# A change to a kernel

A Trainium2 kernel in raw Bass. Each change is traced through the code before it is run; then its result is given, and at the end why.

## The inputs

The reference program's inputs, by name, type and shape:

~~~text
L0_attn_x: float32 [32, 256, 128]
L0_attn_Wqkv: float32 [384, 128]
L0_attn_bqkv: float32 [384]
L0_attn_Wproj: float32 [128, 128]
L0_attn_bproj: float32 [128]
L0_ffn_w_router: float32 [128, 8]
L0_ffn_wi: float32 [8, 128, 512]
L0_ffn_wo: float32 [8, 512, 128]
~~~

## The kernel

This version passes the check below. Parts that the changes do not touch are left out, as marked.

~~~python
from contextlib import ExitStack
import numpy as np
import concourse.bass as bass
from concourse import mybir
F32 = mybir.dt.float32
F16 = mybir.dt.float16
I32 = mybir.dt.int32
ALU = mybir.AluOpType
ACT = mybir.ActivationFunctionType
AX = mybir.AxisListType.X
P = 128
B, T, D, H = 32, 256, 128, 16
DH = D // H
NTOK = B * T
TILES = NTOK // P
PAIRS = B // 2
PT = 2 * T
TP = PT // P
G = 4
HG = H // G
TERMS = 3
KR_ROWS = TERMS * HG * DH
M_ROWS = KR_ROWS + HG
CH = 32
NCH = T // CH
NE, CAP, FF = 8, 64, 512
NGRP = 8
SLOTS = NE * NGRP * CAP
ROW = D + 4
XROW = ROW + 2
COPIES = 4
EPS = 1e-5
SCALE = float(DH) ** -0.5
MSCALE = 256.0
BIG = 32768.0
DUMP = NGRP * CAP
NOWHERE = 1.0e6
def constants():
# ... lines 39 to 41 left out
    rt = np.tile(rope.T, (H, 1))
# ... lines 43 to 48 left out
    f["order"] = np.tile(8.0 - np.arange(NE), (P, TILES))
    f["grp"] = np.tile(np.arange(TILES) // (TILES // NGRP) * CAP, (P, 1))
    f["tok"] = rows[:, None] + P * np.arange(TILES)[None, :]
    f["dump"] = NTOK + rows[:, None] + P * np.arange(DUMP // P)[None, :]
    f["slot_e"] = np.tile(np.arange(SLOTS // P) // (SLOTS // P // NE), (P, 1))
# ... lines 54 to 62 left out
    before = (rows[:, None] < rows[None, :]).astype(np.float16)
    q, r = np.arange(CH), np.arange(CH)
    kmask = np.where(q[None, :] > r[:, None], -BIG, 0.0)
    return {
# ... lines 67 to 70 left out
        "kmask": np.tile(kmask, (1, G * PT // CH)).astype(np.float16),
        "qhot": np.tile(np.eye(CH) * BIG, (1, G * NCH * HG)).astype(np.float16),
        "kones": np.stack([np.where(np.arange(HG)[:, None] == hh, MSCALE, 0.0) * np.ones((1, G * PT)) for hh in range(HG)]).astype(np.float16),
    }, at
def sweep(eng, body, start, loop_from, loop_to, end):
    for n in range(start, loop_from):
        body(n, n % 2, n // 2)
    with eng.Fori(0, (loop_to - loop_from) // 2) as it:
        for k in range(2):
            n0 = loop_from + k
            body(it * 2 + n0, n0 % 2, it + n0 // 2)
    for n in range(loop_to, end):
        body(n, n % 2, n // 2)
def within(n, lo, hi):
    return lo <= n < hi if isinstance(n, int) else True
def need(eng, sem, value):
    if not isinstance(value, int) or value > 0:
        eng.wait_ge(sem, value)
def hold(eng, sem, value, seen):
    if not isinstance(value, int):
        eng.wait_ge(sem, value)
        eng.sem_inc(seen, 1)
    elif value > 0:
        eng.wait_ge(sem, value)
def pair_of(view, n):
    return view[n] if isinstance(n, int) else view[bass.ds(n, 1)].rearrange("a p t d -> p (a t) d")
def attend_and_mix(nc, a, at):
    ctx = ExitStack()
    with ctx:
        def sb(name, shape, dt=F32):
            return ctx.enter_context(nc.sbuf_tensor(name, shape, dt))
        def sem(name):
            return ctx.enter_context(nc.semaphore(name))
        def sem2(name):
            return [sem(f"{name}{i}") for i in range(2)]
        qk_dram = nc.dram_tensor("qk_parts", (PAIRS, 4, P, PT), F16, kind="Internal").ap()
        m_dram = nc.dram_tensor("maxima", (2, 2, P, CH), F16, kind="Internal").ap()
        slot_dram = nc.dram_tensor("slot_rows", (SLOTS, ROW), F32, kind="Internal").ap()
        acc_dram = nc.dram_tensor("sum_rows", (NTOK + DUMP, D), F32, kind="Internal").ap()
        cf = sb("cf_sb", [P, a["cf"].shape[1]])
        def const(name):
            return cf[:, at[name][0]:at[name][1]]
        before = sb("before_sb", [P, P], F16)
        ones16 = sb("ones16", [P, P], F16)
# ... lines 115 to 123 left out
        b_all = sb("b_all", [P, D])
        xd = sb("xd", [P, TILES, XROW])
# ... lines 126 to 138 left out
        x_res = [shared[:, 6 * PT + PT * i:6 * PT + PT * (i + 1)].rearrange("p (t d) -> p t d", t=TP) for i in range(2)]
# ... lines 140 to 153 left out
        stage = [sb(f"stage{i}", [P, TP, XROW]) for i in range(2)]
        lg = sb("lg", [P, TILES, NE])
        PS = ctx.enter_context(nc.psum_tensor("PS", [P, 8 * 512], F32))
        def bank(k, n=1):
            return PS[:, 512 * k:512 * (k + n)]
# ... lines 159 to 163 left out
        xt_ps = sem("xt_ps"); xt_done = sem("xt_done")
# ... lines 165 to 168 left out
        r_dve = sem("route_dve"); r_exp = sem("route_exp"); r_hot = sem("route_hot"); r_ps = sem("route_ps")
        r_kept = sem("route_kept"); r_beside = sem("route_beside"); r_pool = sem("route_pool")
        routed = sem("routed")
# ... lines 172 to 174 left out
        xres_in = sem2("xres_in"); xres_done = sem("xres_done")
# ... lines 176 to 187 left out
        SPE = SLOTS // NE // P
# ... lines 189 to 198 left out
        def wide(t):
            return t.rearrange("p (t e) -> p t e", e=NE)
        def each(t):
            return t[:, :, None].to_broadcast([P, TILES, NE])
        e_lg, tmp = [x_in[k][:].rearrange("p t d -> p (t d)") for k in range(2)]
        hot32 = [xn[k][:].rearrange("p t d -> p (t d)") for k in range(2)]
        hot16 = [lg[:].bitcast(F16).rearrange("p t e -> p (t e)")[:, PT * k:PT * k + PT] for k in range(2)]
        queued = [xt[k][:] for k in range(2)]
        tile_room = [parts[k][:].bitcast(F32).rearrange("p j t -> p (j t)") for k in range(2)]
        ahead_in_tile = [tile_room[k][:, 0:PT] for k in range(2)]
        tile_total = [tile_room[k][:, PT:2 * PT] for k in range(2)]
        total, top0, top1, rank0, rank1, place, pos, over = [zero_tile[:, TILES * k:TILES * k + TILES] for k in range(8)]
        top, rank = [top0, top1], [rank0, rank1]
        block = ctx.enter_context(nc.Block())
        def task_view(t):
            b_, c = divmod(t, NCH)
            i = NCH - 1 - c // 2 if c % 2 == 0 else NCH // 2 - 1 - c // 2
            if i >= NCH // 2:
                return b_, i, bank(3, 2).rearrange("p (g t) -> p g t", g=G)
            return b_, i, bank(5).rearrange("p (g t) -> p g t", g=G)
        @block.sync
        def _(sp):
# ... lines 221 to 237 left out
            def norm(n, u, h):
                if within(n, 1, PAIRS - 1):
                    need(sp, xn_done, n * TP)
                    sp.dma_start(x_in[1 - u][:], pair_of(x_v, n + 1)).then_inc(x_loaded[1 - u], 16)
                if within(n, 0, PAIRS):
                    fill = slot_fill[:, None, :].to_broadcast([P, SLOTS // P // PAIRS, ROW])
                    sp.dma_start(pair_of(slot_v, n), fill).then_inc(s_slot0, 16)
                if within(n, 1, PAIRS + 1):
                    v = 1 - u
                    sp.wait_ge(xn_done, n * TP)
                    sp.dma_start(xd[:, bass.ds(n * TP - TP, TP), 0:D], xn[v][:]).then_inc(xd_copied[v], 16)
                if within(n, 3, PAIRS + 3):
                    v = 1 - u
                    sp.wait_ge(low_done, 2 * (n - 2))
                    sp.dma_start(qk_dram[bass.ds(n - 3, 1)].rearrange("a x p t -> p (a x) t"),
                                 parts[v][:]).then_inc(parts_stored[v], 16)
# ... lines 254 to 264 left out
            def part_rows(pair, part):
                return qk_dram[pair, part].rearrange("(g r) t -> r g t", g=G) if isinstance(pair, int) else \
                    qk_dram[bass.ds(pair, 1), part].rearrange("a (g r) t -> r (a g) t", g=G)
            Q_HI, Q_LO, K_HI, K_LO = range(4)
            def load_max_operands(n, v):
                for term, part in enumerate((Q_HI, Q_HI, Q_LO)):
                    sp.dma_start(qb[v][32 * term:32 * term + 32], part_rows(n, part)).then_inc(qb_loaded[v], 16)
                for term, part in enumerate((K_HI, K_LO, K_HI)):
                    sp.dma_start(kr[v][32 * term:32 * term + 32], part_rows(n, part)).then_inc(kr_loaded[v], 16)
            def load_main_operands(n, v):
                for term, part in enumerate((Q_HI, Q_HI, Q_LO)):
                    sp.dma_start(qm[v][32 * term:32 * term + 32], part_rows(n, part)).then_inc(qm_loaded[v], 16)
                for term, part in enumerate((K_HI, K_LO, K_HI)):
                    for hh in range(HG):
                        r0 = 32 * term + DH * hh
                        src = part_rows(n, part)[DH * hh:DH * hh + DH]
                        sp.dma_start(kp[v][hh][r0:r0 + DH], src).then_inc(kp_loaded[v], 16)
            sp.wait_ge(parts_stored[0], 16)
            sp.wait_ge(s_init, 16 * 12)
            load_max_operands(0, 0)
            for n in range(15, PAIRS + 3):
                norm(n, n % 2, n // 2)
            sp.wait_ge(parts_stored[0], 16 * PAIRS // 2)
            sp.wait_ge(parts_stored[1], 16 * PAIRS // 2)
            def attend(n, u, h):
                w = 1 - u
                if within(n, -1, PAIRS - 1):
                    need(sp, s1_ps, 8 * n)
                    load_main_operands(n + 1, w)
                if within(n, -1, PAIRS - 2):
                    hold(sp, qbd_done, 8 * (n + 1), seen_sp)
                    hold(sp, mx_ps, 16 * (n + 1), seen_sp)
                    load_max_operands(n + 2, u)
                if within(n, 0, PAIRS):
                    if isinstance(n, int) and n == 0:
                        sp.wait_ge(routed, 1)
                    need(sp, scattered[u], 128 * h)
                    sp.dma_start(stage[u][:], xd[:, bass.ds(n * TP, TP), :]).then_inc(stage_in[u], 16)
                    need(sp, sum_stored[u], 16 * h)
                    sp.dma_start(x_res[u], pair_of(x_v, n)).then_inc(xres_in[u], 16)
                if within(n, -1, PAIRS - 1):
                    for b_ in range(2):
                        sp.wait_ge(mt_done, 2 * (n + 1) + b_ + 1)
                        sp.dma_start(m_dram[w, b_], mxt[:, b_, :]).then_inc(m_out[b_], 16)
                        sp.wait_ge(m_out[b_], 16 * (n + 2))
                        sp.dma_start(qm[w][KR_ROWS:M_ROWS, :, b_ * T:(b_ + 1) * T],
                                     m_dram[w, b_].rearrange("(r g i) q -> r g (i q)", r=HG, g=G)).then_inc(m_in[b_], 16)
                if within(n, 1, PAIRS + 1):
                    sp.wait_ge(res_done, 2 * n)
                    sp.dma_start(pair_of(acc_v, n - 1), x_res[w]).then_inc(sum_stored[w], 16)
            sweep(sp, attend, -1, 1, 13, 17)
            def expert(e):
                u = e % 2
                if e == 0:
                    sp.wait_ge(scattered[0], 128 * PAIRS // 2)
                    sp.wait_ge(scattered[1], 128 * PAIRS // 2)
                    sp.wait_ge(res_done, 2 * PAIRS)
                if e >= 2:
                    sp.wait_ge(eo_ps, e - 1)
                    sp.wait_ge(eo_done, e - 1)
                sp.dma_start(sl[u][:, :, 0:ROW], slot_dram[e * SPE * P:(e + 1) * SPE * P, :]
                             .rearrange("(t p) d -> p t d", p=P)).then_inc(sl_in[u], 16)
                sp.dma_start(wi[u], a["wi"][e]).then_inc(we_in[u], 16)
                sp.dma_start(wo[u].rearrange("p (c d) -> p c d", c=FF // P), a["wo"][e].rearrange("(c p) d -> p c d", p=P)).then_inc(we_in[u], 16)
# ... lines 329 to 337 left out
        def _(pe):
# ... lines 339 to 344 left out
            def norm(n, u, h):
                w = 1 - u
                if within(n, 1, PAIRS + 1):
                    pe.wait_ge(xt_done, n)
                    need(pe, v_kept, 2 * (n - 1))
                    need(pe, lg_kept, 2 * (n - 1))
                    for t in range(TP):
                        c = t % 2 * (D + NE)
                        ins = nc.tensor.matmul(bank(4 + t // 2)[:, c:c + D + NE], xt[w][:, P * t:P * t + P], w_vr[:],
                                               start=True, stop=True)
                        if t % 2:
                            ins.then_inc(v_ps, 1)
                    for j in range(2):
                        need(pe, rot_done, 4 * (n - 2) + j + 1)
                        nc.tensor.matmul(bank(j), w_qk[:, j, :], xt[w][:], start=True, stop=True).then_inc(proj_ps, 1)
                if within(n, 0, PAIRS):
                    pe.wait_ge(xn_done, TP * (n + 1))
                    need(pe, xt_done, n - 1)
                    for t in range(TP):
                        ins = nc.tensor.transpose(bank(6 + u)[:, P * t:P * t + P], xn[u][:, t, :], ident)
                    ins.then_inc(xt_ps, 1)
                if within(n, 1, PAIRS + 1):
                    for j in range(2, 4):
                        need(pe, rot_done, 4 * (n - 2) + j + 1)
                        nc.tensor.matmul(bank(j), w_qk[:, j, :], xt[w][:], start=True, stop=True).then_inc(proj_ps, 1)
            sweep(pe, norm, 0, 2, 16, 17)
            pe.wait_ge(rot_done, 4 * PAIRS)
            pe.wait_ge(r_hot, 2)
            for k in range(2):
                nc.tensor.matmul(bank(k), before[:], hot16[k], start=True, stop=True)
                nc.tensor.matmul(bank(2 + k), ones16[:], hot16[k], start=True, stop=True).then_inc(r_ps, 1)
            pe.wait_ge(s_init, 16 * 12)
            pe.wait_ge(r_kept, 4)
            def max_task(n, v, t, loads):
                b_, i, view = task_view(t)
                if t % NCH == 0:
                    pe.wait_ge(qbd_done, 8 * n + 4 * (b_ + 1))
                if t == 0:
                    pe.wait_ge(kr_loaded[v], 48 * loads)
                need(pe, mx_done, 16 * n + t - 1)
                for g in range(G):
                    if i:
                        nc.tensor.matmul(view[:, g, 0:CH * i], qbd[b_][0:KR_ROWS, g, i].rearrange("p h q -> p (h q)"),
                                         kr[v][0:KR_ROWS, g, b_ * T:b_ * T + CH * i], start=True, stop=True)
                    ins = nc.tensor.matmul(view[:, g, CH * i:CH * i + CH], qbd[b_][:, g, i].rearrange("p h q -> p (h q)"),
                                           kr[v][:, g, b_ * T + CH * i:b_ * T + CH * i + CH], start=True, stop=True)
                ins.then_inc(mx_ps, 1)
            def attend(n, u, h):
                w = 1 - u
                loads = h + 1 if u == 0 else h + 2
                main, ahead, behind = within(n, 0, PAIRS), within(n, -1, PAIRS - 1), within(n, 1, PAIRS + 1)
                for k in range(2 * G):
                    b_, g = divmod(k, G)
                    if main:
                        if k == 0:
                            pe.wait_ge(qm_loaded[u], 48 * (h + 1))
                            pe.wait_ge(kp_loaded[u], 192 * (h + 1))
# ... lines 402 to 447 left out
                    if (k == 0 and behind) or (k > 0 and main):
# ... lines 449 to 451 left out
                        pe.wait_ge(p0_exp, m + 1)
                        pe.wait_ge(p1_exp, m + 1)
                        if pg == 0:
                            pe.wait_ge(vp_done[pb], 4 * (n + 1))
# ... lines 456 to 461 left out
                                ins = nc.tensor.matmul(dst, vp[pb][:, j, G * pg + hh, :], src, start=(pg == 0 and j == 0),
                                                       stop=(pg >= 2 and j == 1), skip_group_check=True)
                        ins.then_inc(pv_unit, 1)
            sweep(pe, attend, -1, 1, 13, 17)
            for e in range(NE):
                u = e % 2
                pe.wait_ge(sl_in[u], 16 * (e // 2 + 1))
                if e == 0:
                    pe.wait_ge(res_done, 2 * PAIRS)
                need(pe, st_done, e)
                for t in range(SPE):
# ... lines 473 to 488 left out
        def _(act):
            def norm(n, u, h):
                if within(n, 0, PAIRS):
                    act.wait_ge(mv_done, TP * (n + 1))
                    need(act, rstd_done, n)
                    if isinstance(n, int) and n == 0:
                        act.wait_ge(s_cf, 16)
                    nc.scalar.activation(dev[:], mv[:, :, 1], ACT.Sqrt, bias=const("eps")).then_inc(dev_done, 1)
                if within(n, 1, PAIRS + 1):
                    for s in range(2):
                        act.wait_ge(v_ps, 2 * (n - 1) + s + 1)
                        src = bank(4 + s)[:, 0:2 * (D + NE)].rearrange("p (t c) -> p t c", t=2)[:, :, 0:D]
                        nc.scalar.copy(v_all[:, bass.ds(n * TP - TP + 2 * s, 2), :], src).then_inc(v_kept, 1)
                if within(n, 0, PAIRS):
                    act.wait_ge(shift_done, n + 1)
                    if within(n, 2, 99):
                        need(act, xt_ps, n - 1)
                        act.wait_ge(xd_copied[u], 16 * h)
                    for t in range(TP):
                        nc.scalar.activation(xn[u][:, t, :], x_in[u][:, t, :], ACT.Identity, bias=shift[:, t:t + 1],
                                             scale=rstd[:, t:t + 1]).then_inc(xn_done, 1)
                    act.wait_ge(xt_ps, n + 1)
                    need(act, v_ps, 2 * (n - 1))
                    need(act, proj_ps, 4 * (n - 1))
                    nc.scalar.copy(xt[u][:], bank(6 + u)).then_inc(xt_done, 1)
                if within(n, 2, PAIRS + 2):
                    for s in range(2):
                        act.wait_ge(sum_done, 2 * (n - 2) + s + 1)
                        need(act, parts_stored[u], 16 * (h - 1) if True else 0) if within(n, 4, 99) else None
                        nc.scalar.copy(parts[u][:, 2 * s, :], rot[u][:, 2 * s, :]).then_inc(high_done, 1)
            for n in range(2):
                norm(n, n % 2, n // 2)
# ... lines 521 to 524 left out
                norm(it * 2 + 5, 1, it + 2)
            for n in range(16, 18):
                norm(n, n % 2, n // 2)
            act.wait_ge(r_dve, 2)
            nc.scalar.activation(e_lg, e_lg, ACT.Exp).then_inc(r_exp, 1)
            for k in range(2):
                act.wait_ge(parts_stored[k], 16 * PAIRS // 2)
            act.wait_ge(r_ps, 2)
            for k in range(2):
                nc.scalar.copy(tile_total[k], bank(2 + k)).then_inc(r_kept, 1)
                nc.scalar.copy(ahead_in_tile[k], bank(k)).then_inc(r_kept, 1)
            act.wait_ge(low_done, 2 * PAIRS)
            def spread_v(n, b_, j):
                src = v_all[:, bass.ds(n * TP + 2 * b_ + j, 1), :].rearrange("p a (g h d) -> p (a g) h d", g=G, h=HG)
                for g in range(G):
                    off = 9 * g if g < 3 else 0
                    ins = nc.scalar.copy(vp[b_][:, j, G * g:G * g + HG, off:off + DH], src[:, g])
                    if g % 2:
                        ins.then_inc(vp_done[b_], 1)
            def attend(n, u, h):
                main, behind = within(n, 0, PAIRS), within(n, 1, PAIRS + 1)
                if isinstance(n, int) and n == -1:
                    act.wait_ge(s_vones, 1)
                    spread_v(0, 0, 0)
                    spread_v(0, 0, 1)
                for k in range(2 * G):
                    q = k % 2
                    if main:
                        m = 8 * n + k
                        act.wait_ge(s0_ps, m + 1)
                        need(act, pv_unit, m - 1)
                        nc.scalar.activation(p0[q].rearrange("p h t -> p (h t)"), bank(0, 2), ACT.Exp, scale=SCALE).then_inc(p0_exp, 1)
                        act.wait_ge(s1_ps, m + 1)
                        nc.scalar.activation(p1[q].rearrange("p h t -> p (h t)"), bank(2), ACT.Exp, scale=SCALE).then_inc(p1_exp, 1)
                    if (k == 0 and behind) or (k == 4 and main):
                        done = 2 * n - 1 if k < 4 else 2 * n
                        act.wait_ge(pv_unit, 8 * n if k == 0 else 8 * n + 4)
                        need(act, ytr_ps, done)
                        nc.scalar.copy(y_u[:].rearrange("p s t -> p (s t)"), bank(6)).then_inc(yu_done, 1)
                    if k in (1, 2) and main:
                        if k == 1:
                            need(act, pv_unit, 8 * n)
                        spread_v(n, 1, k - 1)
                    if k in (5, 6) and within(n, 0, PAIRS - 1):
                        if k == 5:
                            act.wait_ge(pv_unit, 8 * n + 4)
                        spread_v(n + 1, 0, k - 5)
                    if (k == 2 and behind) or (k == 6 and main):
                        done = 2 * n - 1 if k < 4 else 2 * n
                        act.wait_ge(yt_ps, done + 1)
                        need(act, out_ps, done)
                        nc.scalar.copy(y_t[:], bank(7)[:, 0:T]).then_inc(yt_done, 1)
            sweep(act, attend, -1, 1, 13, 17)
            for e in range(NE):
                u = e % 2
                act.wait_ge(st_ps, e + 1)
                need(act, h_ps, 4 * (e - 1))
                nc.scalar.copy(s_t[u][:], bank(7)).then_inc(st_done, 1)
                for c in range(FF // P):
                    act.wait_ge(h_ps, 4 * e + c + 1)
# ... lines 585 to 587 left out
        def _(dve):
# ... lines 589 to 597 left out
            def rotate(n, u, j):
                dve.wait_ge(proj_ps, 4 * (n - 2) + j + 1)
                if within(n, 4, 99):
                    need(dve, low_done, 2 * (n - 3))
                nc.vector.scalar_tensor_tensor(
                    out=rot[u][:, j, :].rearrange("p (b t) -> p b t", b=2), in0=bank(j).rearrange("p (b t) -> p b t", b=2),
                    scalar=b_qk[:, j:j + 1], in1=tables[j][:, None, :].to_broadcast([P, 2, T]),
                    op0=ALU.add, op1=ALU.mult).then_inc(rot_done, 1)
            def norm(n, u, h):
                if within(n, 2, PAIRS + 2):
                    for s in range(2):
                        dve.wait_ge(v_ps, 2 * (n - 2) + s + 1)
                        dve.wait_ge(v_kept, 2 * (n - 2) + s + 1)
                        src = bank(4 + s)[:, 0:2 * (D + NE)].rearrange("p (t c) -> p t c", t=2)[:, :, D:D + NE]
                        nc.vector.tensor_copy(lg[:, bass.ds(n * TP - 2 * TP + 2 * s, 2), :], src).then_inc(lg_kept, 1)
                if within(n, 0, PAIRS):
                    dve.wait_ge(x_loaded[u], 16 * (h + 1))
                    for t in range(TP):
                        nc.vector.bn_stats(stats[:, t, :], x_in[u][:, t, :]).then_inc(stats_done, 1)
                    for t in range(TP):
                        hold(dve, stats_done, TP * n + t + 1, seen_dve)
                        nc.vector.bn_aggr(mv[:, t, :], stats[:, t, :]).then_inc(mv_done, 1)
                if within(n, 2, PAIRS + 2):
                    rotate(n, u, 0)
                if within(n, 0, PAIRS):
                    dve.wait_ge(dev_done, n + 1)
                    need(dve, xn_done, TP * n)
                    nc.vector.reciprocal(rstd[:], dev[:]).then_inc(rstd_done, 1)
                    dve.wait_ge(rstd_done, n + 1)
                    nc.vector.scalar_tensor_tensor(out=shift[:], in0=mv[:, :, 0], scalar=-1.0, in1=rstd[:],
                                                   op0=ALU.mult, op1=ALU.mult).then_inc(shift_done, 1)
                if within(n, 2, PAIRS + 2):
                    rotate(n, u, 1)
                    rotate(n, u, 2)
                    rotate(n, u, 3)
# ... lines 633 to 636 left out
                norm(it * 2 + 5, 1, it + 2)
            for n in range(16, 18):
                norm(n, n % 2, n // 2)
            steps = [0]
            def after(ins):
                steps[0] += 1
                ins.then_inc(r_dve, 1)
                dve.wait_ge(r_dve, steps[0])
            dve.wait_ge(lg_kept, 2 * PAIRS)
            dve.wait_ge(xn_done, TP * PAIRS)
            dve.wait_ge(xt_ps, PAIRS)
            dve.wait_ge(s_dump0, 16)
            for i in range(2):
                dve.wait_ge(xd_copied[i], 16 * PAIRS // 2)
            after(nc.vector.reduce_max(total, lg[:], AX))
            after(nc.vector.tensor_tensor(wide(e_lg), lg[:], each(total), ALU.subtract))
            dve.wait_ge(r_exp, 1)
            after(nc.vector.reduce_sum(total, wide(e_lg), AX))
            after(nc.vector.reciprocal(total, total))
            after(nc.vector.tensor_tensor(wide(e_lg), wide(e_lg), each(total), ALU.mult))
            for k in range(2):
                after(nc.vector.reduce_max(top[k], wide(e_lg), AX))
                after(nc.vector.tensor_tensor(wide(tmp), wide(e_lg), each(top[k]), ALU.is_equal))
                after(nc.vector.tensor_tensor(tmp, tmp, const("order"), ALU.mult))
                after(nc.vector.reduce_max(rank[k], wide(tmp), AX))
                after(nc.vector.tensor_tensor(wide(hot32[k]), wide(tmp), each(rank[k]), ALU.is_equal))
                nc.vector.tensor_copy(hot16[k], hot32[k]).then_inc(r_hot, 1)
                if k == 0:
                    after(nc.vector.scalar_tensor_tensor(out=e_lg, in0=hot32[0], scalar=-2.0, in1=e_lg, op0=ALU.mult, op1=ALU.add))
            nc.vector.tensor_scalar(xd[:, :, D + 1], rank[0], -1.0, float(NE), ALU.mult, ALU.add).then_inc(r_beside, 1)
            nc.vector.tensor_copy(xd[:, :, D], const("tok")).then_inc(r_beside, 1)
            nc.vector.tensor_copy(xd[:, :, D + 2], top[0]).then_inc(r_beside, 1)
            nc.vector.tensor_copy(xd[:, :, D + 3], top[1]).then_inc(r_beside, 1)
            dve.wait_ge(s_init, 16 * 12)
            masks = const("head_rows")
            def spread_q(n, v, b_, hh, h):
                if hh == 0 and b_ == 0:
                    dve.wait_ge(qb_loaded[v], 48 * (h + 1))
                if hh == 0:
                    need(dve, mx_ps, 16 * (n - 1) + 8 * (b_ + 1))
                nc.vector.tensor_scalar(qbd[b_][0:KR_ROWS, :, :, hh, :],
                                        qb[v][0:KR_ROWS, :, b_ * T:b_ * T + T].rearrange("p g (i q) -> p g i q", q=CH),
                                        masks[0:KR_ROWS, hh:hh + 1], None, ALU.mult).then_inc(qbd_done, 1)
            for hh in range(HG):
                spread_q(0, 0, 0, hh, 0)
            def attend(n, u, h):
                w = 1 - u
                main, ahead, behind = within(n, 0, PAIRS), within(n, -1, PAIRS - 1), within(n, 1, PAIRS + 1)
                for k in range(2 * G):
                    if ahead and k < 4:
                        spread_q(n + 1, w, 1, k, None)
                    if k >= 4 and within(n, -1, PAIRS - 2):
                        spread_q(n + 2, u, 0, k - 4, h + 1)
                    if ahead:
                        for t in (2 * k, 2 * k + 1):
                            b_, i, view = task_view(t)
                            dve.wait_ge(mx_ps, 16 * (n + 1) + t + 1)
                            if t % NCH == 0:
                                need(dve, m16_done, 2 * n + b_ + 1)
                            nc.vector.reduce_max(mx[:, b_, :, i], view[:, :, 0:CH * (i + 1)], AX).then_inc(mx_done, 1)
                        if k % 4 == 3:
                            dve.wait_ge(mx_done, 16 * (n + 1) + 8 * (b_ + 1))
                            need(dve, mt_done, 2 * n + b_ + 1)
                            nc.vector.tensor_scalar(mx16[:, b_, :], mx[:, b_].rearrange("p g i -> p (g i)"), -1.0 / MSCALE, None,
                                                    ALU.mult).then_inc(m16_done, 1)
                            dve.wait_ge(m16_done, 2 * (n + 1) + b_ + 1)
                            need(dve, m_out[b_], 16 * (n + 1))
                            nc.vector.transpose(mxt[:, b_, :], mx16[:, b_, :]).then_inc(mt_done, 1)
                    if (k == 1 and behind) or (k == 5 and main):
                        done = 2 * n - 1 if k < 4 else 2 * n
                        dve.wait_ge(ytr_ps, done + 1)
                        need(dve, yt_ps, done)
                        v4 = bank(7).rearrange("p (j s c) -> p j s c", j=2, s=2)
                        for j in range(2):
                            va = v4[:, j, 0, :].rearrange("p (h c) -> p h c", h=HG)[:, :, 0:27].rearrange("p h (g e) -> p h g e", e=9)
                            vb = v4[:, j, 1, :].rearrange("p (h c) -> p h c", h=HG)
                            nc.vector.reciprocal(y_r[:, j, 0, :, :], va[:, :, :, DH]).then_inc(yr_done, 1)
                            nc.vector.reciprocal(y_r[:, j, 1, :, 0], vb[:, :, DH]).then_inc(yr_done, 1)
                        for j in range(2):
                            va = v4[:, j, 0, :].rearrange("p (h c) -> p h c", h=HG)[:, :, 0:27].rearrange("p h (g e) -> p h g e", e=9)
                            vb = v4[:, j, 1, :].rearrange("p (h c) -> p h c", h=HG)
                            yv = y_n[:, j, :].rearrange("p (g h d) -> p h g d", g=G, h=HG)
                            dve.wait_ge(yr_done, 4 * done + 2 * j + 2)
                            nc.vector.tensor_tensor(yv[:, :, 0:3, :], va[:, :, :, 0:DH], y_r[:, j, 0, :, :, None].to_broadcast([P, HG, 3, DH]),
                                                    ALU.mult).then_inc(yn_done, 1)
                            nc.vector.tensor_tensor(yv[:, :, 3, :], vb[:, :, 0:DH], y_r[:, j, 1, :, 0:1].to_broadcast([P, HG, DH]),
                                                    ALU.mult).then_inc(yn_done, 1)
                    if (k == 3 and behind) or (k == 7 and main):
                        done = 2 * n - 1 if k < 4 else 2 * n
                        b_ = 1 if k < 4 else 0
                        dve.wait_ge(out_ps, done + 1)
                        dve.wait_ge(xres_done, n if k < 4 else n + 1)
                        v = w if k < 4 else u
                        rows = x_res[v][:, 2 * b_:2 * b_ + 2, :]
                        nc.vector.tensor_tensor(rows, bank(7)[:, 0:T].rearrange("p (j d) -> p j d", j=2),
                                                rows, ALU.add).then_inc(res_done, 1)
            sweep(dve, attend, -1, 1, 13, 17)
            for e in range(NE):
                u = e % 2
                dve.wait_ge(sl_in[u], 16 * (e // 2 + 1))
                need(dve, moe_out[u], 64 * (e // 2))
                first = meta[u][:, :, 0]
                gate = meta[u][:, :, 1]
                nc.vector.tensor_scalar(first, sl[u][:, :, D + 1], float(e), None, ALU.is_equal).then_inc(d_meta, 1)
                nc.vector.tensor_tensor(meta[u][:, :, 2], sl[u][:, :, D + 2], sl[u][:, :, D + 3], ALU.subtract).then_inc(d_meta, 1)
                nc.vector.tensor_tensor(meta_i[u][:], sl[u][:, :, D], const("dump"), ALU.min).then_inc(idx_done, 1)
                dve.wait_ge(d_meta, 4 * e + 2)
                nc.vector.tensor_tensor(gate, first, meta[u][:, :, 2], ALU.mult).then_inc(d_meta, 1)
                dve.wait_ge(d_meta, 4 * e + 3)
                nc.vector.tensor_tensor(gate, gate, sl[u][:, :, D + 3], ALU.add).then_inc(d_meta, 1)
# ... lines 747 to 751 left out
        def _(pool):
# ... lines 753 to 762 left out
            for i in range(2):
                for hh in range(HG):
                    nc.gpsimd.memset(kp[i][hh][:].bitcast(F32), 0.0).then_inc(kp_zero, 1)
            def norm(n, u, h):
                for s in range(2):
                    pool.wait_ge(rot_done, 4 * (n - 2) + 2 * s + 2)
                    nc.gpsimd.tensor_tensor(rot[u][:, 2 * s, :], rot[u][:, 2 * s, :], rot[u][:, 2 * s + 1, :], ALU.add).then_inc(sum_done, 1)
                for s in range(2):
                    pool.wait_ge(high_done, 2 * (n - 2) + s + 1)
                    nc.gpsimd.tensor_tensor(parts[u][:, 2 * s + 1, :], rot[u][:, 2 * s, :], parts[u][:, 2 * s, :], ALU.subtract).then_inc(low_done, 1)
            sweep(pool, norm, 2, 2, 16, 18)
            steps = [0]
            def after(ins):
                steps[0] += 1
                ins.then_inc(r_pool, 1)
                pool.wait_ge(r_pool, steps[0])
            pool.wait_ge(r_kept, 4)
            pool.wait_ge(proj_ps, 4 * PAIRS)
            pool.wait_ge(r_beside, 4)
            npt = TILES // NGRP
            tv = [t.rearrange("p (g i e) -> p g i e", g=NGRP, i=npt) for t in tile_total]
# ... lines 784 to 791 left out
            for k in range(2):
# ... lines 793 to 803 left out
                if k == 0:
                    after(ins)
            ins.then_inc(routed, 1)
            pool.wait_ge(ball_done, 1)
            pool.wait_ge(s_slot0, 16 * PAIRS)
            def attend(n, u, h):
                main = within(n, 0, PAIRS)
                if main:
                    pool.wait_ge(xres_in[u], 16 * (h + 1))
                    nc.gpsimd.tensor_tensor(x_res[u], x_res[u], b_all[:, None, :].to_broadcast([P, TP, D]), ALU.add).then_inc(xres_done, 1)
                    hold(pool, stage_in[u], 16 * (h + 1), seen_pool)
                for k in range(2 * G):
                    if main:
                        t, c = divmod(k, 2)
                        nc.gpsimd.indirect_dma_start(
                            slot_dram, bass.IndirectOffsetOnAxis(ap=stage[u][:].bitcast(I32)[:, t, ROW + c:ROW + c + 1], axis=0),
                            stage[u][:, t, 0:ROW], None, bounds_check=SLOTS - 1, oob_is_err=False).then_inc(scattered[u], 16)
            sweep(pool, attend, 0, 2, 16, 16)
            pool.wait_ge(s_dump0, 16)
            for u in range(2):
                pool.wait_ge(sum_stored[u], 16 * PAIRS // 2)
            for e in range(NE):
                u = e % 2
                pool.wait_ge(idx_done, e + 1)
                pool.wait_ge(eo_done, e + 1)
                if e:
                    pool.wait_ge(moe_out[1 - u], 64 * ((e + 1) // 2))
                for t in range(SPE):
                    nc.gpsimd.indirect_dma_start(
# ... lines 833 to 835 left out
def kernel(**inputs):
# ... lines 837 to 858 left out
    args = {n: nc.dram_tensor(n, v.shape, mybir.dt.from_np(v.dtype), kind="ExternalInput").ap() for n, v in arrays.items()}
    args["out"] = nc.dram_tensor("out", (NTOK, D), F32, kind="ExternalOutput").ap()
# ... lines 861 to 864 left out
~~~

## The check

Each version is built for the chip and then run in the instruction-level simulator with its race detector on. The run must end, and the outputs must be finite and agree with the reference within bounds. A version can fail by a data race, a semaphore race, a deadlock, NaN or inf, wrong values, a read of memory that it has not written, or a refusal by the build. The simulator fills memory that was never written with NaN and refuses most reads of bytes that still belong to an earlier tile.

## Change 1, to the kernel above

~~~diff
--- before.py
+++ after.py
@@ -92,6 +92,11 @@
         eng.sem_inc(seen, 1)
     elif value > 0:
         eng.wait_ge(sem, value)
+def sent_beside(n, u, h):
+    if not isinstance(n, int):
+        return [(n - 3, 1 - u, h - 1 if u else h - 2)]
+    pairs = [n - 3] if 3 <= n < 13 else [2 * n - 16, 2 * n - 15] if 13 <= n < 16 else []
+    return [(p, p % 2, p // 2) for p in pairs]
 def pair_of(view, n):
     return view[n] if isinstance(n, int) else view[bass.ds(n, 1)].rearrange("a p t d -> p (a t) d")
 def attend_and_mix(nc, a, at):
@@ -296,10 +301,6 @@
                     hold(sp, mx_ps, 16 * (n + 1), seen_sp)
                     load_max_operands(n + 2, u)
                 if within(n, 0, PAIRS):
-                    if isinstance(n, int) and n == 0:
-                        sp.wait_ge(routed, 1)
-                    need(sp, scattered[u], 128 * h)
-                    sp.dma_start(stage[u][:], xd[:, bass.ds(n * TP, TP), :]).then_inc(stage_in[u], 16)
                     need(sp, sum_stored[u], 16 * h)
                     sp.dma_start(x_res[u], pair_of(x_v, n)).then_inc(xres_in[u], 16)
                 if within(n, -1, PAIRS - 1):
@@ -309,10 +310,15 @@
                         sp.wait_ge(m_out[b_], 16 * (n + 2))
                         sp.dma_start(qm[w][KR_ROWS:M_ROWS, :, b_ * T:(b_ + 1) * T],
                                      m_dram[w, b_].rearrange("(r g i) q -> r g (i q)", r=HG, g=G)).then_inc(m_in[b_], 16)
+                for pair, v, hp in sent_beside(n, u, h):
+                    if isinstance(n, int) and pair == 0:
+                        sp.wait_ge(routed, 1)
+                    need(sp, scattered[v], 128 * hp)
+                    sp.dma_start(stage[v][:], xd[:, bass.ds(pair * TP, TP), :]).then_inc(stage_in[v], 16)
                 if within(n, 1, PAIRS + 1):
                     sp.wait_ge(res_done, 2 * n)
                     sp.dma_start(pair_of(acc_v, n - 1), x_res[w]).then_inc(sum_stored[w], 16)
-            sweep(sp, attend, -1, 1, 13, 17)
+            sweep(sp, attend, -1, 3, 13, 17)
             def expert(e):
                 u = e % 2
                 if e == 0:
@@ -368,13 +374,20 @@
                         need(pe, rot_done, 4 * (n - 2) + j + 1)
                         nc.tensor.matmul(bank(j), w_qk[:, j, :], xt[w][:], start=True, stop=True).then_inc(proj_ps, 1)
             sweep(pe, norm, 0, 2, 16, 17)
+            pe.wait_ge(s_init, 16 * 12)
             pe.wait_ge(rot_done, 4 * PAIRS)
-            pe.wait_ge(r_hot, 2)
-            for k in range(2):
-                nc.tensor.matmul(bank(k), before[:], hot16[k], start=True, stop=True)
-                nc.tensor.matmul(bank(2 + k), ones16[:], hot16[k], start=True, stop=True).then_inc(r_ps, 1)
-            pe.wait_ge(s_init, 16 * 12)
-            pe.wait_ge(r_kept, 4)
+            pe.wait_ge(v_kept, 2 * PAIRS)
+            pe.wait_ge(lg_kept, 2 * PAIRS)
+            pe.wait_ge(xt_done, PAIRS)
+            def queues():
+                pe.wait_ge(r_hot, 2)
+                pe.wait_ge(p0_exp, 16)
+                pe.wait_ge(p1_exp, 16)
+                pe.wait_ge(res_done, 3)
+                for i in range(2):
+                    nc.tensor.matmul(bank(i), before[:], hot16[i], start=True, stop=True)
+                    nc.tensor.matmul(bank((2, 7)[i]), ones16[:], hot16[i], start=True, stop=True).then_inc(r_ps, 1)
+                pe.wait_ge(r_kept, 4)
             def max_task(n, v, t, loads):
                 b_, i, view = task_view(t)
                 if t % NCH == 0:
@@ -395,6 +408,8 @@
                 main, ahead, behind = within(n, 0, PAIRS), within(n, -1, PAIRS - 1), within(n, 1, PAIRS + 1)
                 for k in range(2 * G):
                     b_, g = divmod(k, G)
+                    if isinstance(n, int) and (n, k) == (2, 0):
+                        queues()
                     if main:
                         if k == 0:
                             pe.wait_ge(qm_loaded[u], 48 * (h + 1))
@@ -462,7 +477,7 @@
                                 ins = nc.tensor.matmul(dst, vp[pb][:, j, G * pg + hh, :], src, start=(pg == 0 and j == 0),
                                                        stop=(pg >= 2 and j == 1), skip_group_check=True)
                         ins.then_inc(pv_unit, 1)
-            sweep(pe, attend, -1, 1, 13, 17)
+            sweep(pe, attend, -1, 3, 13, 17)
             for e in range(NE):
                 u = e % 2
                 pe.wait_ge(sl_in[u], 16 * (e // 2 + 1))
@@ -525,14 +540,6 @@
                 norm(it * 2 + 5, 1, it + 2)
             for n in range(16, 18):
                 norm(n, n % 2, n // 2)
-            act.wait_ge(r_dve, 2)
-            nc.scalar.activation(e_lg, e_lg, ACT.Exp).then_inc(r_exp, 1)
-            for k in range(2):
-                act.wait_ge(parts_stored[k], 16 * PAIRS // 2)
-            act.wait_ge(r_ps, 2)
-            for k in range(2):
-                nc.scalar.copy(tile_total[k], bank(2 + k)).then_inc(r_kept, 1)
-                nc.scalar.copy(ahead_in_tile[k], bank(k)).then_inc(r_kept, 1)
             act.wait_ge(low_done, 2 * PAIRS)
             def spread_v(n, b_, j):
                 src = v_all[:, bass.ds(n * TP + 2 * b_ + j, 1), :].rearrange("p a (g h d) -> p (a g) h d", g=G, h=HG)
@@ -549,6 +556,16 @@
                     spread_v(0, 0, 1)
                 for k in range(2 * G):
                     q = k % 2
+                    if isinstance(n, int) and (n, k) == (0, 1):
+                        act.wait_ge(r_dve, 2)
+                        nc.scalar.activation(e_lg, e_lg, ACT.Exp).then_inc(r_exp, 1)
+                    if isinstance(n, int) and (n, k) == (2, 0):
+                        for i in range(2):
+                            act.wait_ge(parts_stored[i], 16 * PAIRS // 2)
+                        act.wait_ge(r_ps, 2)
+                        for i in range(2):
+                            nc.scalar.copy(ahead_in_tile[i], bank(i)).then_inc(r_kept, 1)
+                            nc.scalar.copy(tile_total[i], bank((2, 7)[i])).then_inc(r_kept, 1)
                     if main:
                         m = 8 * n + k
                         act.wait_ge(s0_ps, m + 1)
@@ -574,7 +591,7 @@
                         act.wait_ge(yt_ps, done + 1)
                         need(act, out_ps, done)
                         nc.scalar.copy(y_t[:], bank(7)[:, 0:T]).then_inc(yt_done, 1)
-            sweep(act, attend, -1, 1, 13, 17)
+            sweep(act, attend, -1, 3, 13, 17)
             for e in range(NE):
                 u = e % 2
                 act.wait_ge(st_ps, e + 1)
@@ -637,36 +654,6 @@
                 norm(it * 2 + 5, 1, it + 2)
             for n in range(16, 18):
                 norm(n, n % 2, n // 2)
-            steps = [0]
-            def after(ins):
-                steps[0] += 1
-                ins.then_inc(r_dve, 1)
-                dve.wait_ge(r_dve, steps[0])
-            dve.wait_ge(lg_kept, 2 * PAIRS)
-            dve.wait_ge(xn_done, TP * PAIRS)
-            dve.wait_ge(xt_ps, PAIRS)
-            dve.wait_ge(s_dump0, 16)
-            for i in range(2):
-                dve.wait_ge(xd_copied[i], 16 * PAIRS // 2)
-            after(nc.vector.reduce_max(total, lg[:], AX))
-            after(nc.vector.tensor_tensor(wide(e_lg), lg[:], each(total), ALU.subtract))
-            dve.wait_ge(r_exp, 1)
-            after(nc.vector.reduce_sum(total, wide(e_lg), AX))
-            after(nc.vector.reciprocal(total, total))
-            after(nc.vector.tensor_tensor(wide(e_lg), wide(e_lg), each(total), ALU.mult))
-            for k in range(2):
-                after(nc.vector.reduce_max(top[k], wide(e_lg), AX))
-                after(nc.vector.tensor_tensor(wide(tmp), wide(e_lg), each(top[k]), ALU.is_equal))
-                after(nc.vector.tensor_tensor(tmp, tmp, const("order"), ALU.mult))
-                after(nc.vector.reduce_max(rank[k], wide(tmp), AX))
-                after(nc.vector.tensor_tensor(wide(hot32[k]), wide(tmp), each(rank[k]), ALU.is_equal))
-                nc.vector.tensor_copy(hot16[k], hot32[k]).then_inc(r_hot, 1)
-                if k == 0:
-                    after(nc.vector.scalar_tensor_tensor(out=e_lg, in0=hot32[0], scalar=-2.0, in1=e_lg, op0=ALU.mult, op1=ALU.add))
-            nc.vector.tensor_scalar(xd[:, :, D + 1], rank[0], -1.0, float(NE), ALU.mult, ALU.add).then_inc(r_beside, 1)
-            nc.vector.tensor_copy(xd[:, :, D], const("tok")).then_inc(r_beside, 1)
-            nc.vector.tensor_copy(xd[:, :, D + 2], top[0]).then_inc(r_beside, 1)
-            nc.vector.tensor_copy(xd[:, :, D + 3], top[1]).then_inc(r_beside, 1)
             dve.wait_ge(s_init, 16 * 12)
             masks = const("head_rows")
             def spread_q(n, v, b_, hh, h):
@@ -679,10 +666,84 @@
                                         masks[0:KR_ROWS, hh:hh + 1], None, ALU.mult).then_inc(qbd_done, 1)
             for hh in range(HG):
                 spread_q(0, 0, 0, hh, 0)
+            steps = [0]
+            def last_step():
+                if steps[0]:
+                    dve.wait_ge(r_dve, steps[0])
+            def counted(ins):
+                steps[0] += 1
+                ins.then_inc(r_dve, 1)
+            def mark(k):
+                last_step()
+                counted(nc.vector.tensor_tensor(wide(tmp), wide(e_lg), each(top[k]), ALU.is_equal))
+            def order(k):
+                last_step()
+                counted(nc.vector.tensor_tensor(tmp, tmp, const("order"), ALU.mult))
+            def first_marked(k):
+                last_step()
+                counted(nc.vector.reduce_max(rank[k], wide(tmp), AX))
+            def one_hot(k):
+                last_step()
+                counted(nc.vector.tensor_tensor(wide(hot32[k]), wide(tmp), each(rank[k]), ALU.is_equal))
+            def best(k):
+                last_step()
+                counted(nc.vector.reduce_max(top[k], wide(e_lg), AX))
+            def route(n, k):
+                if (n, k) == (0, 0):
+                    dve.wait_ge(xn_done, TP * PAIRS)
+                    dve.wait_ge(xt_ps, PAIRS)
+                    dve.wait_ge(s_dump0, 16)
+                    for i in range(2):
+                        dve.wait_ge(xd_copied[i], 16 * PAIRS // 2)
+                    dve.wait_ge(lg_kept, 2 * PAIRS)
+                    counted(nc.vector.reduce_max(total, lg[:], AX))
+                    last_step()
+                    counted(nc.vector.tensor_tensor(wide(e_lg), lg[:], each(total), ALU.subtract))
+                if (n, k) == (0, 2):
+                    dve.wait_ge(r_exp, 1)
+                    counted(nc.vector.reduce_sum(total, wide(e_lg), AX))
+                    last_step()
+                    counted(nc.vector.reciprocal(total, total))
+                if (n, k) == (0, 3):
+                    last_step()
+                    counted(nc.vector.tensor_tensor(wide(e_lg), wide(e_lg), each(total), ALU.mult))
+                if (n, k) == (0, 4):
+                    best(0)
+                if (n, k) == (0, 5):
+                    mark(0)
+                if (n, k) == (0, 6):
+                    order(0)
+                if (n, k) == (0, 7):
+                    first_marked(0)
+                if (n, k) == (1, 0):
+                    one_hot(0)
+                if (n, k) == (1, 1):
+                    last_step()
+                    nc.vector.tensor_copy(hot16[0], hot32[0]).then_inc(r_hot, 1)
+                    counted(nc.vector.scalar_tensor_tensor(out=e_lg, in0=hot32[0], scalar=-2.0, in1=e_lg, op0=ALU.mult, op1=ALU.add))
+                if (n, k) == (1, 2):
+                    best(1)
+                if (n, k) == (1, 3):
+                    mark(1)
+                if (n, k) == (1, 4):
+                    order(1)
+                if (n, k) == (1, 5):
+                    first_marked(1)
+                if (n, k) == (1, 6):
+                    one_hot(1)
+                if (n, k) == (1, 7):
+                    last_step()
+                    nc.vector.tensor_copy(hot16[1], hot32[1]).then_inc(r_hot, 1)
+                    nc.vector.tensor_scalar(xd[:, :, D + 1], rank[0], -1.0, float(NE), ALU.mult, ALU.add).then_inc(r_beside, 1)
+                    nc.vector.tensor_copy(xd[:, :, D], const("tok")).then_inc(r_beside, 1)
+                    nc.vector.tensor_copy(xd[:, :, D + 2], top[0]).then_inc(r_beside, 1)
+                    nc.vector.tensor_copy(xd[:, :, D + 3], top[1]).then_inc(r_beside, 1)
             def attend(n, u, h):
                 w = 1 - u
                 main, ahead, behind = within(n, 0, PAIRS), within(n, -1, PAIRS - 1), within(n, 1, PAIRS + 1)
                 for k in range(2 * G):
+                    if isinstance(n, int):
+                        route(n, k)
                     if ahead and k < 4:
                         spread_q(n + 1, w, 1, k, None)
                     if k >= 4 and within(n, -1, PAIRS - 2):
@@ -730,7 +791,7 @@
                         rows = x_res[v][:, 2 * b_:2 * b_ + 2, :]
                         nc.vector.tensor_tensor(rows, bank(7)[:, 0:T].rearrange("p (j d) -> p j d", j=2),
                                                 rows, ALU.add).then_inc(res_done, 1)
-            sweep(dve, attend, -1, 1, 13, 17)
+            sweep(dve, attend, -1, 3, 13, 17)
             for e in range(NE):
                 u = e % 2
                 dve.wait_ge(sl_in[u], 16 * (e // 2 + 1))
@@ -771,6 +832,12 @@
                     pool.wait_ge(high_done, 2 * (n - 2) + s + 1)
                     nc.gpsimd.tensor_tensor(parts[u][:, 2 * s + 1, :], rot[u][:, 2 * s, :], parts[u][:, 2 * s, :], ALU.subtract).then_inc(low_done, 1)
             sweep(pool, norm, 2, 2, 16, 18)
+            def add_bias(n, u, h):
+                pool.wait_ge(xres_in[u], 16 * (h + 1))
+                nc.gpsimd.tensor_tensor(x_res[u], x_res[u], b_all[:, None, :].to_broadcast([P, TP, D]), ALU.add).then_inc(xres_done, 1)
+            pool.wait_ge(ball_done, 1)
+            for n in range(3):
+                add_bias(n, n % 2, n // 2)
             steps = [0]
             def after(ins):
                 steps[0] += 1
@@ -804,21 +871,17 @@
                 if k == 0:
                     after(ins)
             ins.then_inc(routed, 1)
-            pool.wait_ge(ball_done, 1)
             pool.wait_ge(s_slot0, 16 * PAIRS)
             def attend(n, u, h):
-                main = within(n, 0, PAIRS)
-                if main:
-                    pool.wait_ge(xres_in[u], 16 * (h + 1))
-                    nc.gpsimd.tensor_tensor(x_res[u], x_res[u], b_all[:, None, :].to_broadcast([P, TP, D]), ALU.add).then_inc(xres_done, 1)
-                    hold(pool, stage_in[u], 16 * (h + 1), seen_pool)
-                for k in range(2 * G):
-                    if main:
-                        t, c = divmod(k, 2)
-                        nc.gpsimd.indirect_dma_start(
-                            slot_dram, bass.IndirectOffsetOnAxis(ap=stage[u][:].bitcast(I32)[:, t, ROW + c:ROW + c + 1], axis=0),
-                            stage[u][:, t, 0:ROW], None, bounds_check=SLOTS - 1, oob_is_err=False).then_inc(scattered[u], 16)
-            sweep(pool, attend, 0, 2, 16, 16)
+                add_bias(n, u, h)
+                for pair, v, hp in sent_beside(n, u, h):
+                    hold(pool, stage_in[v], 16 * (hp + 1), seen_pool)
+                    for t in range(TP):
+                        for c in range(2):
+                            nc.gpsimd.indirect_dma_start(
+                                slot_dram, bass.IndirectOffsetOnAxis(ap=stage[v][:].bitcast(I32)[:, t, ROW + c:ROW + c + 1], axis=0),
+                                stage[v][:, t, 0:ROW], None, bounds_check=SLOTS - 1, oob_is_err=False).then_inc(scattered[v], 16)
+            sweep(pool, attend, 3, 3, 13, 16)
             pool.wait_ge(s_dump0, 16)
             for u in range(2):
                 pool.wait_ge(sum_stored[u], 16 * PAIRS // 2)
~~~

### Trace

1. The diff in order.
- `sent_beside` is new. It maps step n to the pairs staged then: n-3 in the body, and two per step at 13 to 15.
- sp: the `stage` load moves after the m loop, together with its `routed` and `scattered` waits. `x_res` no longer follows `routed`. The loop bounds become 3 and 13.
- pe: the prefix-count matmuls move to `queues()` at (2,0), using banks 0, 1, 2, 7. Before attention there are waits on `v_kept`, `lg_kept` and `xt_done`.
- act: the Exp moves to (0,1) and the four copies to (2,0).
- dve: the routing chain becomes `route(n, k)`, spread over n=0 and n=1.
- pool: `add_bias` runs for pairs 0 to 2 before routing. The scatter then lags by three pairs, with loop 3 to 13.

2. PSUM in `queues()`. Could banks 0 to 2 still be read by the Exp activations? `pe.wait_ge(p0_exp, 16)` and `pe.wait_ge(p1_exp, 16)` cover units 0..15, which are all the units of n=0 and n=1. Bank 7 is last read by the residual add. The adds come at (0,7), (1,3) and (1,7), so `res_done` 3 closes it. Afterwards `r_kept` 4 holds pe until act has copied all four banks. The Trainium skill's PSUM page makes two engines in one bank and quadrant a collision, and these waits keep them apart.

3. Banks at the start of attention. The old `r_kept` wait is gone from there. Banks 0 to 3 have `rot_done` 64, banks 4 and 5 have `v_kept` 32 and `lg_kept` 32, and banks 6 and 7 have `xt_done` 16. All are covered.

4. DVE chain.
- (0,0) counts the reduce_max as 1 and the subtract as 2.
- act at (0,1) waits `r_dve` 2 and runs Exp. DVE at (0,2) waits `r_exp` 1.
- The reciprocal, the multiply, `best`, `mark`, `order`, `first_marked` and `one_hot` each follow `last_step()`, which waits the full count. The Trainium skill's Vector page says the DRAIN does not make a read after a write safe, and the waits supply what is needed.
- `hot16[0]` lies in `lg`, whose last reader is step 2, long since waited. The -2 update of `e_lg` follows the wait after `one_hot(0)`.
- (1,7) waits the last count, writes `hot16[1]`, and then the four `xd` columns with `r_beside`.
The buffers `x_in` and `xn` were released by `xn_done`, `xt_ps` and `xd_copied` at (0,0).

5. Does the interleaving lock up? act at (0,1) needs only unit 0's scores, and DVE (0,0) needs only norm counts. At pe (2,0), `r_hot` 2 and `res_done` 3 come from DVE (1,7), which needs `xres_done` 2 and PE work of n=1. Pool supplies biases 0 and 1 first. Bias 2 waits `xres_in[0]` 32. The sp load for pair 2 needs `s1_ps` 16, `qbd_done` 24, `mx_ps` 48 and `sum_stored[0]` 16, all available by the end of n=1. Pool then enters routing. The PE lines 402 to 447 are left out; the printed waits show no cycle.

6. Aliases. `x_res` lies in `shared`; the definitions around it are left out. Before `attend`, sp has both `parts_stored` totals, which require `low_done` 32 and therefore the last uses of `rot`. act keeps `low_done` 32 before `p0`. `tile_room` lies in `parts`, and act waits both `parts_stored` totals before writing it. No printed line shows a conflict.

7. Stage counts. In the loop, `n0 = 3` gives body(2·it+3, 1, it+1), so pair 2·it, v=0, hp=it. Next comes body(2·it+4, 0, it+2), so pair 2·it+1, v=1, hp=it. A middle trip, it=2 with n=7, gives pair 4 and waits `scattered[0]` 256, which is pairs 0 and 2. The tail: n=13 stages 10 and 11, n=14 stages 12 and 13, n=15 stages 14 and 15. At n=13 pair 10 waits `scattered[0]` 640, from five even pairs. Every pair is staged once, and pool uses the same list.

8. Where is `routed` waited? The line is `if isinstance(n, int) and pair == 0: sp.wait_ge(routed, 1)`. Integer steps on sp are -1, 0, 1, 2 and 13 to 16. For -1 to 2 `sent_beside` returns an empty list, for 13 to 15 it returns pairs 10 to 15, and for 16 it is empty. Pair 0 belongs to n=3, the first loop trip, where n is a loop expression and `isinstance(n, int)` is false. The wait is therefore never emitted. Before the change it was emitted at the integer step n=0.

9. Does another wait order pool's `xd` writes before this load? Pool's routing ends with `ins.then_inc(routed, 1)`. The scatter reads its indices from columns `ROW + c` of `stage`, a copy of `xd`, so routing must write those two columns; the writing lines 793 to 803 are left out. The load reads `xd[:, bass.ds(pair * TP, TP), :]`, all XROW columns. On sp at n=3 its predecessors are:
- `s1_ps` 24, `qbd_done` 32 and `mx_ps` 64;
- `sum_stored[1]` 16, from pair 1;
- `mt_done` 9 and 10, with `m_out`;
- `scattered[0]` at 0, met at once.
DVE reaches `mt_done` 10 in (3,7) before that step's residual add. The adds before it need `xres_done` at most 3, which pool gave before routing. `xres_done` 4 is the first such count after `routed`, and the transpose does not need it. pe at (2,0) waits on act's `r_kept`, which precedes the pool routing rather than following it. No printed chain leads from the end of routing to this load.

10. Could later loads be protected by the first? Pair 1 at n=4 waits `scattered[1]` 0, and the `x_res` load there waits only on stores. Pair 0's scatter follows `routed` in pool's own order, but pair 0's stage contents were read earlier. Pool's `hold` on `stage_in` orders the scatter after the load, not the load after routing.

11. Weighing. The PSUM reuse, the DVE chain and the lagged counts hold. The missing `routed` wait leaves the sp DMA read of `xd` unordered with pool's writes of the place columns. This is structural on every schedule, even if routing usually finishes in time. On a chip, late routing would also give bad scatter indices. The forecast is a data race on `xd`, met at the first loop trip of sp's `attend`.

Verdict before the run: it fails with a data race (chance of passing: 6 in 100).

### Result

The version failed with a data race.

~~~text
RaceCondition: Single-core race (core 0)
READ(xd) without proper synchronization with prior op WRITE(xd) which is Pool instruction #126, but this READ is only synchronized with Pool instructions through #98. The current op is SDMA packets on HWDGE queue of SP (qSPDynamicHW) engines 0,1,2,3,4,5,6,7,8,9,10,11,12,13,14,15 (#224 on engine 0).
Prior Instruction I-6763 :  PL TensorCopy wait:S[route_pool]>=26 out=[dt.int32@xd_set+132:[[8576, 128], [134, 64]]] in=[dt.float32@zero_tile_set+384:[[512, 128], [1, 64]]]  update:S[route_pool]++1
Current Instruction I-465 :  SP DMACopy out=[dt.float32@stage0_set:[[536, 128], [1, 536]]] in=[dt.float32@xd_set:R[SP_tmp_463][[8576, 128], [1, 536]]] queue=qSPDynamicHW mode=Copy oob_is_err=True cce_op=AluOpType.bypass single_packet=False ant_dge_precooked=False  update:S[stage_in0]+=16
~~~

## Trying a fix

Steps 8 and 9 found this fault. The int32 write at `xd_set+132`, stride 134, is column `ROW` of all 64 tiles, Pool #126. SP's `stage0_set` load is ordered with Pool only through #98, as `routed` is never waited on. One wait at integer step 2 precedes every load.

~~~diff
--- before.py
+++ after.py
@@ -311,7 +311,7 @@
                         sp.dma_start(qm[w][KR_ROWS:M_ROWS, :, b_ * T:(b_ + 1) * T],
                                      m_dram[w, b_].rearrange("(r g i) q -> r g (i q)", r=HG, g=G)).then_inc(m_in[b_], 16)
+                if isinstance(n, int) and n == 2:
+                    sp.wait_ge(routed, 1)
                 for pair, v, hp in sent_beside(n, u, h):
-                    if isinstance(n, int) and pair == 0:
-                        sp.wait_ge(routed, 1)
                     need(sp, scattered[v], 128 * hp)
                     sp.dma_start(stage[v][:], xd[:, bass.ds(pair * TP, TP), :]).then_inc(stage_in[v], 16)
~~~

SP executes the wait before its loop, so every `stage` load follows all of Pool's routing writes. The new risk is a cycle. By then SP has issued the `x_res` load for pair 2, Pool's last bias before routing, and `queues()` needs only `p0_exp` 16, `p1_exp` 16, `res_done` 3 and `r_hot` 2, all from steps 0 and 1. No printed line makes routing need SP's later store. An alias or late count hidden by the race remains possible. Chance of passing: 88 in 100.

The patched version passed the check.

The run confirms that the patched version passes, so `routed` is reached and nothing else fails; it was not run on a chip. It cures the fault. SP's store of pair 1's sums and the loads that open step 3 now also wait for routing, an overlap given up. The forecast's "`queues()` needs only" is false: `queues()` also ends on `pe.wait_ge(r_kept, 4)`, which act supplies at (2,0).

## Why change 1 failed

The deciding rule, a read needing proper synchronization with the prior write, comes from the message. Before the change the wait stood at the integer step n == 0, ahead of the first `stage` load. It is enough as an order because `routed` comes from routing's last instruction. A chip would be exposed too: its engines run in parallel, and a stale `ROW` column is a wrong scatter index. Whether its timing would hit this is not run.

The trace in hindsight. The forecast was right. Steps 8 and 9 decided it and hold. Step 10 is incomplete: by its printed waits pair 1's load at n = 4 has a guard. In the failing order SP first waits `mt_done` 11, which DVE gives at (4,3), after the (3,7) add that waits `xres_done` 4, which Pool gives after `routed`. So later loads were ordered, and pair 0's was the exposed one. Step 5's "only norm counts" is false as written: DVE at (0,0) also waits `s_dump0` 16, which it waited on before the change too, so the step's conclusion stands. Steps 5, 6 and 9 rested partly on left-out lines. The message settles step 9's, since it shows Pool writing column `ROW` of `xd`, and the passing run bears out step 5's reading that nothing locks up.

To carry over. When a wait guarded by a test for an integer n moves to a later step of a partly unrolled sweep, list the steps at which n is a Python integer and check that the guard can still be true at one of them before the first access it protects, or that another wait orders that access.
